# A change to a kernel

A Trainium2 kernel in Tile for eight cores. Each change is traced through the code before it is run; then its result is given, and at the end why.

## The inputs

From the reference program:

~~~python
kernel_name = 'mk_pixart_seq_d1_seqx_r4_915f68'
~~~

The reference program's inputs, by name, type and shape, before any split over the cores:

~~~text
x: bfloat16 [4, 512, 256]
cond_1024: bfloat16 [4, 256]
ctx_768: bfloat16 [4, 512, 192]
L0_xcond_ln1_w: bfloat16 [256]
L0_xcond_ln1_b: bfloat16 [256]
L0_xcond_g1_w: bfloat16 [256, 256]
L0_xcond_g1_b: bfloat16 [256]
L0_xcond_b1_w: bfloat16 [256, 256]
L0_xcond_b1_b: bfloat16 [256]
L0_xcond_ln2_w: bfloat16 [256]
L0_xcond_ln2_b: bfloat16 [256]
L0_xcond_g2_w: bfloat16 [256, 256]
L0_xcond_g2_b: bfloat16 [256]
L0_xcond_b2_w: bfloat16 [256, 256]
L0_xcond_b2_b: bfloat16 [256]
L0_xcond_sa_wq: bfloat16 [256, 1024]
L0_xcond_sa_wkv: bfloat16 [256, 2048]
L0_xcond_sa_wo: bfloat16 [1024, 256]
L0_xcond_sa_bo: bfloat16 [256]
L0_xcond_ca_lnc_w: bfloat16 [192]
L0_xcond_ca_lnc_b: bfloat16 [192]
L0_xcond_ca_wq: bfloat16 [256, 1024]
L0_xcond_ca_wkv: bfloat16 [192, 2048]
L0_xcond_ca_wo: bfloat16 [1024, 256]
L0_xcond_ca_bo: bfloat16 [256]
L0_xcond_ff_w1: bfloat16 [256, 1024]
L0_xcond_ff_b1: bfloat16 [1024]
L0_xcond_ff_w2: bfloat16 [1024, 256]
L0_xcond_ff_b2: bfloat16 [256]
~~~

## The kernel

This version passes the check below. Parts that the changes do not touch are left out, as marked.

~~~python
import contextlib
import numpy as np
import ml_dtypes
import concourse.bass as bass
from concourse import mybir
from concourse.replica_groups import (
    get_dma_mask_from_physical,
    logical_to_physical_core_id,
)
BF = mybir.dt.bfloat16
F32 = mybir.dt.float32
AF = mybir.ActivationFunctionType
ALU = mybir.AluOpType
AX = mybir.AxisListType
ET = mybir.EngineType
POOL = ET.Pool
N, D, H, DH, DC, M = 512, 256, 16, 64, 192, 512
EPS = 1e-5
W = "L0_xcond_"
BATCH = ("core_a", "core_b")
SUM_MIN, SUM_MAX = 1e-30, 1e30
def input_shard_spec():
    return {
        "x": (BATCH, None, None),
        "cond_1024": (BATCH, None),
        "ctx_768": (BATCH, None, None),
    }
def _tables():
    inv = 1.0 / 10000.0 ** (np.arange(0, DH, 2, dtype=np.float32) / DH)
    ang = inv[:, None] * np.arange(N, dtype=np.float32)[None, :]
    cos = np.repeat(np.cos(ang), 2, axis=0)
    sin = np.repeat(np.sin(ang), 2, axis=0)
    sin[0::2] *= -1.0
    tab = np.stack([np.tile(cos, (2, 1)), np.tile(sin, (2, 1))], axis=1)
    return np.concatenate([tab, tab[:, :, :256]], axis=2).astype(ml_dtypes.bfloat16)
class Slot:
    def __init__(self, tag):
        self.tag, self.users, self.t = tag, [], None
class Op:
    pass
class Plan:
    def __init__(self, slots):
        self.ops, self.nslots, self.key, self.pos = [], slots, "start", {}
    def at_pos(self, key, pos):
        self.key = key
        self.pos.setdefault(key, pos)
    def sub(self, build):
        keep, self.ops = self.ops, []
        build()
        made, self.ops = self.ops, keep
        return made
    def op(self, eng, dur, fn, deps=(), alloc=(), free=(), at=0.0, rows=128):
        o = Op()
        o.engs, o.durs = (eng, dur) if isinstance(eng, tuple) else ((eng,), (dur,))
        o.fn, o.at, o.key, o.rows = fn, at, self.key, rows
        o.deps = [d for d in deps if d is not None]
        o.alloc, o.free, o.idx = list(alloc), list(free), len(self.ops)
        for s in o.free:
            s.users.append(o)
        self.ops.append(o)
        return o
    @staticmethod
    def run(o, second=False):
        if len(o.engs) > 1:
            o.fn(o.engs[1 if second else 0])
        else:
            o.fn()
    def emit(self, order):
        assert sorted(i if i >= 0 else -1 - i for i in order) == list(range(len(self.ops)))
        for i in order:
            self.run(self.ops[i if i >= 0 else -1 - i], i < 0)
def kernel(tc, ins, outs):
    nc = tc.nc
    w = lambda n: ins[W + n]
    PE, DVE, ACT, PL, SP = nc.tensor, nc.vector, nc.scalar, nc.gpsimd, nc.sync
    ENG = {"PE": PE, "DVE": DVE, "ACT": ACT, "POOL": PL, "SP": SP}
# ... lines 77 to 80 left out
    SBN = {"P": 3, "PT": 4, "rp": 3, "ra": 3, "rb": 3}
    PSUM = {"sm": 5, "o": 1, "mx": 2}
    P = Plan(dict(PSUM, **SBN))
    with contextlib.ExitStack() as es:
        cst = es.enter_context(tc.sbuf_pool(name="cst", bufs=1))
        pr = es.enter_context(tc.sbuf_pool(name="pr", bufs=1))
        ps = es.enter_context(tc.psum_pool(name="ps", bufs=1))
        def take(slot, shape, dt, name):
            slot.t = ps.tile(shape, dt, tag=slot.tag, name=name, bufs=PSUM[slot.tag])
            return slot.t
        def buf(slot, shape, name):
            slot.t = pr.tile(shape, BF, tag=slot.tag, name=name, bufs=SBN[slot.tag])
            return slot.t
        uid = [0]
        def sb(shape, dt, name):
            uid[0] += 1
            return cst.tile(shape, dt, name=f"{name}_{uid[0]}")
# ... lines 98 to 102 left out
        last_ld = []
        def ld(pairs, nbytes, at=0.0, chain=True):
            before = last_ld[-1:]
            def fn():
                for out, src in pairs:
                    SP.dma_start(out=out, in_=src)
            o = op("SP", max(nbytes / 345e3, 0.4 * len(pairs)), fn, before, at=at)
            if chain:
                last_ld.append(o)
            return op("NET", 1.75, lambda: None, [o])
        tile_ = lambda name, shape: cst.tile(shape, BF, name=name)
# ... lines 114 to 119 left out
        for i, nm in enumerate(["ln1_w", "ln1_b", "g1_b", "b1_b"]):
# ... lines 121 to 141 left out
        tabq = tile_("tabq", [128, 2, 256])
# ... lines 143 to 158 left out
        for i, nm in enumerate(["ln2_w", "ln2_b", "g2_b", "b2_b", "ca_lnc_w", "ca_lnc_b"]):
# ... lines 160 to 172 left out
        wo, cwo = tile_("wo", [128, 8, D]), tile_("cwo", [128, 8, D])
        cwq = tile_("cwq", [128, 2, 1024])
# ... lines 175 to 192 left out
        onec = cst.tile([128, 1], BF, name="onec")
        PL.memset(onec[:], 1.0)
        mhalf = cst.tile([128, 4], F32, name="mhalf")
        PL.memset(mhalf[:], -0.5)
        gat = [cst.tile([128, 8, D], BF, name=f"gat{g}") for g in range(2)]
        PL.memset(gat[0][:], 0.0)
        PL.memset(gat[1][:], 0.0)
        vaug = [cst.tile([128, 4, H, 65], BF, name=f"vaug{i}") for i in range(2)]
# ... lines 201 to 203 left out
        def open_gather():
            coll.append(
                es.enter_context(
                    tc.collective(replica_groups=[list(range(8))], shared_outs=[t[:] for t in gat], sems=2)
                )
            )
        def ktiles(dd):
            return [(kt, min(128, dd - kt * 128)) for kt in range(2)]
        def arms():
            for arm in tc.SwitchCoreId([POOL]):
                base, r = arm.logical - arm.logical % 8, arm.logical % 8
                yield arm, r, lambda k: logical_to_physical_core_id(base + k, arm.node_id_4) % 128
        def send_out(g, src):
            for arm, r, phys in arms():
                mask = lambda k: get_dma_mask_from_physical(phys(k), phys(0))
# ... lines 219 to 229 left out
        def copy(eng, out, in_):
            if eng == "ACT":
                ACT.activation(out, in_, AF.Copy)
            else:
                ENG[eng].tensor_copy(out, in_)
        def swapped(src, dd, t, eng, dur, dep, parts):
            res = []
            for c0, c1 in parts:
                def fn(eng=eng, c0=c0, c1=c1):
                    for kt, kn in ktiles(dd):
                        o = t[0:kn, kt, c0:c1].rearrange("k (i two) -> k i two", two=2)
                        i = src[0:kn, kt, c0:c1].rearrange("k (i two) -> k i two", two=2)
                        for e in range(2):
                            copy(eng, o[:, :, e], i[:, :, 1 - e])
                d = 4 * (0.06 + dur * (c1 - c0) / 512)
                res.append(op(eng, (d, d) if isinstance(eng, tuple) else d, fn, [dep]))
            return res
        def mod_cols(i, dep):
            cols = cst.tile([128, 2, 8], F32, name=f"cols{i}")
            ac = cst.tile([128, 2, 2], F32, name=f"ac{i}")
            s = Slot("mx")
            def tr():
                pt = take(s, [128, 2, 512], BF, "pt")
                for t in range(2):
                    PE.transpose(pt[:, t, 0:8], prm[i][:, t * 128 : (t + 1) * 128], ident[0:8, 0:8])
            o1 = op("PE", 0.1, tr, dep, alloc=[s])
            def cp():
                DVE.tensor_copy(cols[:], s.t[:, :, 0:8])
                if i == 0:
                    DVE.tensor_copy(ccol[:], cols[:, :, 0])
            o2 = op("DVE", 0.25, cp, [o1], free=[s])
            return cols, ac, o2
        ccol = cst.tile([128, 2], BF, name="ccol")
        def mod_ac(i, cols, ac, base, deps, dep):
            s2 = Slot("mx")
            def mm():
                g = take(s2, [128, 512], F32, "modp")
                first = True
                for j in range(2):
                    for dt in range(2):
                        for kt in range(2):
                            PE.matmul(
                                g[:, j * 2 + dt : j * 2 + dt + 1],
                                mods[2 * i + j][:, kt, dt * 128 : (dt + 1) * 128],
                                ccol[:, kt : kt + 1],
                                start=first,
                                stop=kt == 1,
                                skip_group_check=True,
                            )
                            first = False
            o3 = op("PE", 0.25, mm, deps + [dep], alloc=[s2])
            g1 = cst.tile([128, 2], F32, name=f"g1c{i}")
            def cols_fn():
                g = s2.t
                DVE.scalar_tensor_tensor(g1[:], cols[:, :, base + 2], 1.0, g[:, 0:2], ALU.add, ALU.add)
                DVE.tensor_tensor(ac[:, 0, :], g1[:], cols[:, :, base], ALU.mult)
                DVE.tensor_tensor(ac[:, 1, :], g1[:], cols[:, :, base + 1], ALU.mult)
                DVE.tensor_tensor(ac[:, 1, :], ac[:, 1, :], cols[:, :, base + 3], ALU.add)
                DVE.tensor_tensor(ac[:, 1, :], ac[:, 1, :], g[:, 2:4], ALU.add)
            return op("DVE", 0.65, cols_fn, [o3] + deps, free=[s2])
        def norm_t(src, nt, dd, ac, acop, dstT, off, deps, first=False):
            mv = sb([128, nt, 2], F32, "mv")
            rs = sb([128, nt], F32, "rs")
            xh = sb([128, nt, dd], BF, "xh")
            st_ops = []
            st = sb([128, nt, 6], F32, "st6")
            for t0 in range(0, nt, 2):
                ts = range(t0, min(t0 + 2, nt))
                def stats(ts=ts):
                    for t in ts:
                        DVE.bn_stats(st[:, t, :], src[:, t, :])
                    for t in ts:
                        DVE.bn_aggr(mv[:, t, :], st[:, t, :])
                st_ops.append(op("DVE", 0.09 + 0.41 * len(ts), stats, [deps[t] for t in ts]))
            def rstd():
                PL.tensor_scalar(rs[:], mv[:, :, 1], EPS, None, ALU.add)
                PL.tensor_tensor(rs[:], rs[:], mhalf[:, 0:nt], ALU.pow)
            o_rs = op("POOL", 0.5 + 0.165 * nt, rstd, st_ops)
            s = Slot("mx")
            trs = []
            for t in range(nt):
                def xhat(eng, t=t):
                    ENG[eng].tensor_scalar(
                        xh[:, t, :], src[:, t, :], mv[:, t, 0:1], rs[:, t : t + 1], ALU.subtract, ALU.mult
                    )
                ox = op("DVE", 0.29, lambda f=xhat: f("DVE"), [o_rs]) if first else op(("DVE", "POOL"), (0.3, 1.2), xhat, [o_rs])
                trs.append(ox)
            def tr():
                p = take(s, [128, 2, 512], BF, "ptr")
                for t in range(nt):
                    for dt, n in ktiles(dd):
                        PE.transpose(p[0:n, dt, t * 128 : (t + 1) * 128], xh[:, t, dt * 128 : dt * 128 + n], ident[:])
            o_tr = op("PE", 0.12 * nt, tr, trs if first else trs + [acop], alloc=[s])
            res = []
            for dt, n in ktiles(dd):
                def ev(eng, dt=dt, n=n):
                    o_, i_ = dstT[0:n, dt, off : off + nt * 128], s.t[0:n, dt, 0 : nt * 128]
                    sc, sh = ac[0:n, 0, dt : dt + 1], ac[0:n, 1, dt : dt + 1]
                    if eng == "ACT":
                        ACT.activation(o_, i_, AF.Identity, bias=sh, scale=sc)
                    else:
                        DVE.tensor_scalar(o_, i_, sc, sh, ALU.mult, ALU.add)
                res.append(op(("ACT", "DVE"), (0.23 + nt * 0.11, 0.15 + nt * 0.08), ev, [o_tr, acop], free=[s]))
            return res
        def rope_pe(i, wt, wops, aT, aops, tab, off, n, out, wdep, tdep):
            res = []
            per = 512 // (2 * n) if n < 512 else 0
            for c0 in range(0, 2, max(per, 1)):
# ... lines 338 to 340 left out
                for s0 in range(0, 2, 2 if per else 1):
                    ss = [0, 1] if per else [s0]
                    sl = Slot("sm")
                    def mm(ss=ss, cs=cs, sl=sl):
                        p = take(sl, [128, len(cs), len(ss), n], F32, "pproj")
                        for c in cs:
# ... lines 347 to 358 left out
                    )
                    def mul(ss=ss, cs=cs, sl=sl, sa=sa):
                        if ss[0] == 0:
                            buf(sa, [128, 1024], "rp")
                        m = len(cs)
                        o = sa.t[:, 0 : 2 * m * n].rearrange("p (c s n) -> p c s n", c=m, s=2)
                        tb = tab[:, ss[0] : ss[0] + len(ss), off : off + n]
                        if m > 1:
                            tb = tb.rearrange("p (o s) n -> p o s n", o=1).to_broadcast([128, m, len(ss), n])
                            DVE.tensor_tensor(o, sl.t[:], tb, ALU.mult)
                        else:
                            DVE.tensor_tensor(o[:, 0, ss[0] : ss[0] + len(ss)], sl.t[:, 0], tb, ALU.mult)
# ... lines 371 to 374 left out
                def add_fn(eng, cs=cs, sa=sa):
                    m = len(cs)
                    o = sa.t[:, 0 : 2 * m * n].rearrange("p (c s n) -> p c s n", c=m, s=2)
                    ENG[eng].tensor_tensor(out[:, cs[0] : cs[0] + m, :], o[:, :, 0], o[:, :, 1], ALU.add)
                w_ = n * len(cs) / 512
                res.append(op(("DVE", "POOL"), (0.06 + 0.275 * w_, 0.07 + 1.05 * w_), add_fn, muls, free=[sa]))
            return res if len(res) == 2 else res * 2
        def rope_dma(i, wt, aT, aops, tab, off, n, out, wdep, tdep):
            f = n / 512
            sa, sr = Slot("ra"), Slot("rb")
# ... lines 385 to 387 left out
                def mm(c=c, sl=sl):
                    p = take(sl, [128, 512], F32, "pproj")
                    j = 2 * i + c
                    for kt in range(2):
                        PE.matmul(
                            p[:, 0:n], wt[:, kt, j * 128 : (j + 1) * 128], aT[:, kt, off : off + n], start=kt == 0, stop=kt == 1
                        )
                o1 = op("PE", 0.45 * f, mm, list(aops) + wdep, alloc=[sl])
                def evac(eng, c=c, sl=sl):
                    if c == 0:
                        buf(sa, [128, 2, 512], "ra")
                    copy(eng, sa.t[:, c, 0:n], sl.t[:, 0:n])
                evs.append(op(("ACT", "DVE"), (0.05 + 0.43 * f, 0.06 + 0.54 * f), evac, [o1] + evs, free=[sl], alloc=[] if c else [sa]))
            def swap():
                buf(sr, [128, 2, 512], "rb")
                o = sr.t[:].rearrange("(q two) c n -> two q c n", two=2)
                a = sa.t[:].rearrange("(q two) c n -> two q c n", two=2)
                for e in range(2):
                    SP.dma_start(out=o[e][:, :, 0:n], in_=a[1 - e][:, :, 0:n])
# ... lines 407 to 417 left out
            return [o6, o6]
        def v_proj(wt, aT, aops, va, hf):
            res = []
            for kt4 in range(4):
                s = Slot("mx")
                def mm(kt4=kt4, s=s):
                    p = take(s, [128, 512], F32, "pv")
                    for kt in range(2):
                        PE.matmul(
                            p[:],
                            aT[:, kt, kt4 * 128 : (kt4 + 1) * 128],
                            wt[:, kt, 1024 + hf * 512 : 1536 + hf * 512],
                            start=kt == 0,
                            stop=kt == 1,
                        )
                o1 = op("PE", 0.44, mm, aops, alloc=[s])
                res.append(
                    op(
                        ("ACT", "DVE"), (0.48, 0.6),
                        lambda eng, kt4=kt4, s=s: copy(
                            eng, va[:, kt4, hf * 8 : hf * 8 + 8, 0:64], s.t[:].rearrange("p (h d) -> p h d", d=64)
                        ),
                        [o1], free=[s],
                    )
                )
            return res
        last_exp, all_tr, norms = [], [], []
        def attend(i, q, qoff, k, va, vops, oT, deps, exact, pieces, rc=None):
            sP = Slot("P")
            nm = sb([128, 4], F32, "nm")
            exps = []
            for c in range(2):
                ss = [Slot("sm") for e in range(2)]
                def mm(c=c, ss=ss):
                    for e in range(2):
                        r = slice(e * 64, e * 64 + 64)
                        s = take(ss[e], [128, 512], F32, "smax")
                        PE.matmul(s[:], q[r, c, qoff : qoff + 128], k[r, c, :], start=True, stop=True)
                o1 = op("PE", 0.22, mm, deps[c], alloc=ss, rows=64)
                for e in range(2):
                    h = 2 * c + e
                    d = o1
                    if exact:
                        def red(h=h, s=ss[e]):
                            DVE.tensor_reduce(nm[:, h : h + 1], s.t[:], axis=AX.X, op=ALU.max, negate=True)
                        d = op("DVE", 0.6, red, [o1], free=[ss[e]])
                    def ex(h=h, s=ss[e]):
                        if h == 0:
                            buf(sP, [128, 4, 512], "P")
                        ACT.activation(sP.t[:, h, :], s.t[:], AF.Exp, bias=nm[:, h : h + 1] if exact else 0.0)
                    exps.append(
                        op("ACT", 0.575 if exact else 0.48, ex, [d] + exps[:1], alloc=[] if h else [sP], free=[ss[e]])
                    )
            last_exp.extend(exps)
            so, sT = Slot("o"), Slot("PT")
            pvs, trs = [], []
            for x in range(pieces):
                hs = range(x * 4 // pieces, (x + 1) * 4 // pieces)
                def tr(x=x, hs=hs):
                    if x == 0:
                        buf(sT, [128, 16, 128], "PT")
                    SP.dma_start_transpose(
                        out=sT.t[:, hs[0] * 4 : hs[-1] * 4 + 4, :],
                        in_=sP.t[:, hs[0] : hs[-1] + 1, :].rearrange("p h n -> p (h n)"),
                    )
# ... lines 483 to 499 left out
                pvs.append(
                    op("PE", 0.13 * len(hs), pv, [t2] + list(vops[i // 2]) + pvs[-1:], alloc=[] if x else [so], free=[sT])
                )
            if rc is None:
                rc = sb([128, 4, 1], F32, "rc")[:]
            on = sb([128, 4, 64], BF, "on")
            def norm():
                DVE.reciprocal(rc, so.t[:, :, 64:65])
                DVE.tensor_tensor(on[:], so.t[:, :, 0:64], rc.to_broadcast([128, 4, 64]), ALU.mult)
            o3 = op("DVE", 0.52, norm, pvs, free=[so])
            norms.append(o3)
            sp = Slot("mx")
            def tr2():
                po = take(sp, [128, 1024], BF, "po")
                for c in range(2):
                    PE.transpose(po[:, c * 128 : (c + 1) * 128], on[:, 2 * c : 2 * c + 2, :], ident[:])
# ... lines 516 to 520 left out
            )
        def out_proj(oT, wot, deps):
            s = Slot("mx")
            def mm():
                y = take(s, [128, 512], F32, "y")
                for c in range(8):
                    PE.matmul(y[:, 0:256], oT[:, c, :], wot[:, c, :], start=c == 0, stop=c == 7)
            return s, op("PE", 0.88, mm, deps, alloc=[s])
# ... lines 529 to 531 left out
            def warm(s=s):
                p = take(s, [128, 512], F32, "warm")
                for e in range(2):
                    PE.matmul(p[:], gat[0][:, 0, 0:128], gat[0][:, 0:2, :], start=True, stop=True)
            op("PE", 0.44, warm, alloc=[s], free=[s], at=2.4)
        P.at_pos("start", -10)
        cols0, ac1, oc0 = mod_cols(0, [L_prm, L_id])
        aco1 = mod_ac(0, cols0, ac1, 1, [oc0], L_mod)
        aT = cst.tile([128, 2, N], BF, name="aT")
        aops = norm_t(x_in, 4, D, ac1, aco1, aT, 0, L_x, True)
        kr = [sb([128, 2, N], BF, "kr") for _ in range(4)]
        cka = sb([128, 8, N], BF, "cka")
        ckr = [cka[:, 2 * i : 2 * i + 2, :] for i in range(4)]
        qr = [sb([128, 2, 256], BF, "qr") for _ in range(4)]
        wks = cst.tile([128, 2, 256], BF, name="wks")
        wqs = cst.tile([128, 2, 256], BF, name="wqs")
        P.at_pos("swap", -9)
        NPE = 1
        wkso = swapped(wkv, D, wks, ("ACT", "DVE"), 0.25, L_k[0], [(0, 256 * NPE)])
        wqso = swapped(wq, D, wqs, ("ACT", "DVE"), 0.25, L_q[0], [(0, 256 * NPE)])
        k_o, q_o, v_o = [], [], []
# ... lines 553 to 564 left out
        cols1, ac2, oc1 = mod_cols(1, [L_prm1])
        cac = cst.tile([128, 2, 2], F32, name="cac")
        def cac_fn():
            for i in range(2):
                DVE.tensor_copy(cac[:, i, :], cols1[:, :, 4 + i])
        oca = op("DVE", 0.2, cac_fn, [oc1])
        aco2 = mod_ac(1, cols1, ac2, 0, [oc0, oc1], L_mod2)
        cT = cst.tile([128, 2, N], BF, name="cT")
        DVE.memset(cT[64:128, 1, :], 0.0)
        cops = norm_t(ctx_in, 4, DC, cac, oca, cT, 0, [L_ctx] * 4)
        cwqs = cst.tile([128, 2, 1024], BF, name="cwqs")
        P.at_pos("cwqs", 4.5)
        cwqso = swapped(cwq, D, cwqs, "POOL", 0.33, L_cwq, [(0, 512), (512, 1024)])
        ck_o, cv_o = [], []
        for i in range(4):
            P.at_pos(f"ckr{i}", 4 + i)
            ck_o.append(rope_dma(i, cwkv, cT, cops, tabc, 0, N, ckr[i], [L_cw[0]], L_tc))
        for hf in range(2):
            P.at_pos(f"vctx{hf}", 6 + hf)
            cv_o.append(v_proj(cwkv, cT, cops + [L_cw[1]], vaug[1], hf))
        xb = cst.tile([128, 2, D], F32, name="xb")
        x1 = cst.tile([128, 2, D], F32, name="x1")
        x1b = cst.tile([128, 2, D], F32, name="x1b")
        x2 = cst.tile([128, 2, D], F32, name="x2")
        x2b = cst.tile([128, 2, D], F32, name="x2b")
        bT = [cst.tile([128, 2, 128], BF, name=f"bT{g}") for g in range(2)]
        fT = [cst.tile([128, 2, 128], BF, name=f"fT{g}") for g in range(2)]
        hT = [cst.tile([128, 8, 128], BF, name=f"hT{g}") for g in range(2)]
        def badd(out, in_, i, deps):
            return op(
                ("POOL", "DVE"), (0.63, 0.34), lambda eng: ENG[eng].tensor_tensor(out, in_, bo[:, i, :], ALU.add), deps + [L_bo]
            )
        def resid(out, s, other, deps):
            return op("DVE", 0.34, lambda: DVE.tensor_tensor(out, s.t[:, 0:256], other, ALU.add), deps, free=[s])
        P.at_pos("xb", 3.0)
        xbo = [badd(xb[:, t, :], x_in[:, t, :], 0, [L_x[0]]) for t in range(2)]
        b_ops, x1bo = [], []
        for g in range(2):
            oT = sb([128, 8, 128], BF, "oT")
            ous = []
            for i in range(4):
                u = g * 4 + i
                dep = [[k_o[i][c], q_o[i][c]] for c in range(2)]
                P.at_pos(f"att{u}", u)
                ous.append(attend(i, qr[i], g * 128, kr[i], vaug[0], v_o, oT, dep, True, 1))
            P.at_pos(f"out{g}", g * 4 + 3.3)
            s, yo = out_proj(oT, wo, ous + [L_wo])
            xo = resid(x1[:, g, :], s, xb[:, g, :], [yo, xbo[g]])
            x1bo.append(badd(x1b[:, g, :], x1[:, g, :], 1, [xo]))
            b_ops.append(norm_t(x1[:, g : g + 1], 1, D, ac1, aco1, bT[g], 0, [xo]))
        rcs = cst.tile([128, 32, 1], F32, name="rcs")
        cqa = [sb([128, 8, 128], BF, "cqa") for g in range(2)]
        cqs = [[t[:, 2 * i : 2 * i + 2, :] for i in range(4)] for t in cqa]
        coT = [sb([128, 8, 128], BF, "oT") for g in range(2)]
        fin = [sb([128, D], BF, "fin") for g in range(2)]
        def cross_out(g, ous, tail=()):
            s, yo = out_proj(coT[g], cwo, list(ous) + [L_cwo])
            xo = resid(x2[:, g, :], s, x1b[:, g, :], [yo, x1bo[g]])
            xb2 = badd(x2b[:, g, :], x2[:, g, :], 2, [xo])
            return norm_t(x2[:, g : g + 1], 1, D, ac2, aco2, fT[g], 0, [xo]), xb2
        def ffn(g, fo, xb2, exps):
            gel = []
            for m in range(2):
                s = Slot("sm")
                def mb(m=m, s=s):
                    p = take(s, [128, 4, 128], F32, "pf")
                    PE.matmul(p[:], fb1[:, m, :], sel[:], start=True, stop=False, skip_group_check=True)
                o0 = op("PE", 0.22, mb, exps + [L_fb], alloc=[s], rows=4)
                def mm(m=m, s=s):
                    for mm_ in range(4):
                        c = slice((m * 4 + mm_) * 128, (m * 4 + mm_ + 1) * 128)
                        for kt in range(2):
                            PE.matmul(
                                s.t[:, mm_, :], fw1[:, kt, c], fT[g][:, kt, :], start=False, stop=kt == 1,
                                skip_group_check=True,
                            )
                o1 = op("PE", 0.48, mm, list(fo) + [o0, L_f1])
                gel.append(
                    op(
                        "ACT", 0.48,
                        lambda m=m, s=s: ACT.activation(hT[g][:, m * 4 : m * 4 + 4, :], s.t[:], AF.Gelu),
                        [o1] + exps, free=[s],
                    )
                )
            s = Slot("mx")
            def mm2():
                y = take(s, [128, 512], F32, "yf")
                for k in range(8):
                    PE.matmul(y[:, 0:256], hT[g][:, k, :], fw2[:, k, :], start=k == 0, stop=k == 7)
            return resid(fin[g][:], s, x2b[:, g, :], [op("PE", 0.88, mm2, gel + [L_f2], alloc=[s]), xb2])
        f_ops, x2bo = [], []
        norms.clear()
        for g in range(2):
            ous = []
            for i in range(4):
                u = 8 + g * 4 + i
                P.at_pos(f"rope{u}", u - 1.6)
                cqo = rope_pe(
                    i, (cwq, cwqs), cwqso[i // 2], bT[g], b_ops[g], tabq[:, :, g * 128 : g * 128 + 128], 0, 128, cqs[g][i],
                    [L_cwq], None,
                )
                P.at_pos(f"att{u}", u)
                dep = [ck_o[i] + cqo] * 2
                rc = rcs[:, g * 16 + i * 4 : g * 16 + i * 4 + 4, :]
                ous.append(
                    attend(i, cqs[g][i], 0, ckr[i], vaug[1], cv_o, coT[g], dep, False, 2 if u == 15 else 1, rc)
                )
            P.at_pos(f"out{2 + g}", 8 + g * 4 + 3.3)
            fo, xb2 = cross_out(g, ous)
            f_ops.append(fo)
            x2bo.append(xb2)
        P.at_pos("flag", 15.6)
        I32 = mybir.dt.int32
        bad = [sb([128, 32], F32, "bad"), sb([128, 32], BF, "bad")]
        flag = cst.tile([1, 1], I32, name="flag")
        flag_v = []
        r32 = rcs[:].rearrange("p n o -> p (n o)")
        def chk():
            DVE.tensor_scalar(bad[0][:], r32, 1.0 / SUM_MIN, None, ALU.is_gt)
            DVE.scalar_tensor_tensor(bad[1][:], r32, 1.0 / SUM_MAX, bad[0][:], ALU.is_lt, ALU.add)
        c1 = op("DVE", 0.3, chk, norms)
        s_f = Slot("mx")
        def cnt():
            take(s_f, [128, 512], F32, "cnt")
            PE.matmul(s_f.t[0:1, 0:32], onec[:], bad[1][:], start=True, stop=True)
        c2 = op("PE", 0.03, cnt, [c1], alloc=[s_f])
        c3 = op(
            "DVE", 0.1,
            lambda: DVE.tensor_reduce(flag[:], s_f.t[0:1, 0:32], axis=AX.X, op=ALU.max), [c2], free=[s_f],
        )
        c4 = op(
            "NET", 0.4, lambda: flag_v.append(nc.values_load(flag[0:1, 0:1], min_val=0, max_val=128)), [c3],
        )
        P.at_pos("gather", 15.5)
        opn = op("POOL", 1.0, open_gather, all_tr)
        def redo_heads(g):
            with tc.For_i(0, 8, 1) as j:
                p = pr.tile([128, 16, 128], BF, tag="P", name="P", bufs=SBN["P"])
                pT = pr.tile([128, 16, 128], BF, tag="PT", name="PT", bufs=SBN["PT"])
                on = rdo[0]
                kq = [p[:, a:b, :].rearrange("p a n -> p (a n)") for a, b in ((8, 12), (12, 13))]
                for t, src in zip(kq, (cka, cqa[g])):
                    DVE.tensor_copy(t, src[:, bass.ds(j, 1), :].rearrange("p o n -> p (o n)"))
                o = take(Slot("o"), [128, 4, 65], F32, "o")
                for e in range(2):
                    r = slice(e * 64, e * 64 + 64)
                    st = take(Slot("sm"), [128, 512], F32, "smax")
                    PE.matmul(st[:], kq[1][r, :], kq[0][r, :], start=True, stop=True)
                    DVE.tensor_reduce(rdo[1][:, e : e + 1], st[:], axis=AX.X, op=ALU.max, negate=True)
                    row = p[:, 4 * e : 4 * e + 4, :].rearrange("p a n -> p (a n)")
                    ACT.activation(row, st[:], AF.Exp, bias=rdo[1][:, e : e + 1])
                    pt = take(Slot("mx"), [128, 4, 128], BF, "pt4")
                    for kt in range(4):
                        PE.transpose(pt[:, kt, :], p[:, 4 * e + kt, :], ident[:])
                    DVE.tensor_copy(pT[:, 4 * e : 4 * e + 4, :], pt[:])
                    for kt in range(4):
                        va = vaug[1][:, kt, bass.ds(j * 2 + e, 1), :].rearrange("p o n -> p (o n)")
                        PE.matmul(
                            o[:, e, :], pT[:, 4 * e + kt, :], va, start=kt == 0, stop=kt == 3, skip_group_check=True
                        )
                DVE.reciprocal(rdo[2][:], o[:, 0:2, 64:65])
                DVE.tensor_tensor(on[:], o[:, 0:2, 0:64], rdo[2][:].to_broadcast([128, 2, 64]), ALU.mult)
                po = take(Slot("mx"), [128, 1024], BF, "po")
                PE.transpose(po[:, 0:128], on[:].rearrange("p e d -> p (e d)"), ident[:])
                DVE.tensor_copy(coT[g][:, bass.ds(j, 1), :], po[:, 0:128].rearrange("p (o n) -> p o n", o=1))
        rdo = [sb([128, 2, 64], BF, "on"), sb([128, 2], F32, "nm"), sb([128, 2, 1], F32, "rc")]
        def redo():
            for g in range(2):
                P.op("PE", 1.0, lambda g=g: redo_heads(g))
                fo, xb2 = cross_out(g, [])
                if g == 0:
                    ffn(g, fo, xb2, [])
        def redo_if():
            steps = P.sub(redo)
            with tc.If(flag_v[0] > 0):
                for o in steps:
                    P.run(o)
        P.at_pos("ffn0", 16)
        fo = ffn(0, f_ops[0], x2bo[0], list(last_exp))
        P.at_pos("if", 16.1)
        chk_op = op("NET", 0.4, redo_if, [c4, fo, opn] + f_ops[1] + [x2bo[1]])
        P.at_pos("ffn1", 17)
        fins = [fo, ffn(1, f_ops[1], x2bo[1], [chk_op] + list(last_exp))]
# ... lines 748 to 751 left out
            def store(g=g):
                dst = outs[0].rearrange("b (h g t) d -> g t (b h) d", h=2, g=2)
                for b in range(2):
                    SP.dma_start(out=dst[g][:, 4 * b : 4 * b + 4], in_=gat[g][:, 4 * b : 4 * b + 4, :])
            op("SP", 3.0, store, [arr])
        P.emit(ORDER)
ORDER = [
    0, 1, 2, 3, 5, 4, 7, 54, 6, 9, 8, 56, 11, 10, 13, 67, 12, 57, 15, 14, 68, 17, 55, 16, 77, 19, 61, 18, 69, 78,
    63, 58, 64, 21, 62, 20, 65, 73, 52, 72, 71, 23, 51, 22, 70, 60, 66, 74, 24, 27, 59, 75, -77, 53, 79, 84, 80, 25,
    28, 81, 85, 89, 31, 82, 26, 86, 83, 95, 90, 29, 32, 104, 87, 96, 92, -92, 105, 171, 97, 37, -89, 30, 106, 98,
    93, 236, 107, 33, 163, 94, -102, 38, 239, 113, 99, 34, 110, 241, 237, 108, 165, 100, 244, 238, 109, 235, 242,
    240, 124, 234, 166, 245, -115, 122, 243, 35, 102, 115, -112, 123, 167, 125, -165, 309, 116, 314, 310, -113, 43,
    36, 157, 317, 311, 161, 117, 44, -104, 315, 133, 318, 39, 312, 131, 118, 162, -159, 316, 170, 132, 168, 246,
    -120, 40, 159, 134, 169, 313, 120, 160, 153, 126, 257, -138, 247, 154, 252, 121, 135, 127, 142, 253, 149, 319,
    136, 155, 260, 150, 258, 254, 180, 151, 255, 261, 45, 259, 138, 320, 181, 256, 47, 140, 46, 152, 325, 141, 326,
    156, -130, 262, -144, 48, 327, 328, 248, -147, 329, 330, 249, -129, 144, 331, 263, 49, 250, 145, 321, 333, 332,
    -131, -252, 334, 41, 322, 50, -140, 268, 147, 148, 264, 271, 335, 42, 269, 273, 172, 265, 270, 323, 274, 266,
    272, -174, 276, 284, 336, 275, -268, 285, 277, 289, -175, 287, 324, 278, 286, 292, 337, 288, -176, 290, 293,
    341, 338, 291, -177, 342, 279, 339, 294, 344, 346, 343, 177, -341, 349, 345, 347, 280, 350, -179, 295, 179, 357,
    281, 348, 191, 358, 282, 351, 211, 192, 360, 296, 359, -284, 193, 361, 297, 209, 194, 298, 352, 210, 362, -300,
    195, 197, 232, 212, 363, 300, 233, 213, -216, 196, 365, 364, 353, 301, 214, 366, 303, 182, 354, 367, 230, 304,
    198, 228, 231, 302, 199, 200, 229, -217, 305, 355, 184, 201, -184, 368, 356, 306, 202, -308, 185, -309, 226,
    203, 186, 188, 427, 227, -207, 217, 412, 204, 187, 428, 369, 413, 382, 205, 429, 218, 370, -415, 430, 189, 219,
    433, 431, 383, 371, 220, -208, 434, 384, -373, 397, 432, 190, 373, 435, 398, 221, 436, -400, 385, 208, 388, 386,
    374, 224, 376, 389, 375, 415, 387, -226, 222, 437, 377, 390, 418, 416, -224, 391, 420, 378, 400, 419, 379, 438,
    417, -382, -381, 401, 403, 421, 439, 402, 392, 496, 405, 440, 466, 404, 497, 441, 481, 467, -499, 406, 393, 422,
    482, -469, 499, 394, 502, -484, 500, 451, 504, 395, 423, 407, 452, 501, 396, 505, 503, 424, -454, 484, 485, 487,
    486, 425, 508, 408, 506, -427, 489, 454, 488, 409, 509, 455, 457, 490, 456, 410, 469, 458, -412, 507, 459, 442,
    470, 460, 471, 491, 510, 443, 472, 445, 444, 473, 511, 474, 446, 461, 492, -448, 475, 528, 493, 512, 531, 513,
    494, 462, -496, 476, 448, 463, 450, -450, 464, 529, -466, 527, 477, 530, 532, 478, 523, 533, 479, 524, 480, 525,
    514, 526, 534, 515, 517, -517, 518, 535, 519, 520, 521, -523, 536, 545, 537, 540, 541, 546, 538, 542, 539, 543,
    547, 544, 548, 549, 550,
]
~~~

## The check

Each version is built for the chip and then run in the instruction-level simulator with its race detector on. The run must end, and the outputs must be finite and agree with the reference within bounds. A version can fail by a data race, a semaphore race, a deadlock, NaN or inf, wrong values, a read of memory that it has not written, or a refusal by the build. The simulator fills memory that was never written with NaN and refuses most reads of bytes that still belong to an earlier tile. Tile gives a tile its slot at its first write; tiles of one tag take their slots in the order in which the code first writes them, while other ready work may be reordered; a deadlock over slots is found when the kernel is built. The race detector takes semaphore waits and drains, with what follows from them, as order. Queue order serves between TensorE's matmuls and transposes, except in the row-tile case below; on another engine it does not order a compute instruction's write after an earlier compute instruction's read, whatever the distance. It also counts as data races, when nothing orders them, two engines on one PSUM bank and 32-partition quadrant, reads included; two matmuls from different row tiles of one tiling mode into one bank and quadrant; and two Pool instructions in which different Q7 cores both read or both write the same 16 partitions, the cores being counted from each operand's start partition. A wait on an engine's compute instruction covers its earlier compute instructions. Most reads of SBUF or PSUM bytes last written under another tensor's name are refused, padding included.

## Change 1, to the kernel above

~~~diff
--- before.py
+++ after.py
@@ -442,9 +442,9 @@
                 )
             return res
         last_exp, all_tr, norms = [], [], []
-        def attend(i, q, qoff, k, va, vops, oT, deps, exact, pieces, rc=None):
+        def attend(i, q, qoff, k, va, vops, oT, deps, sample, pieces, rc):
             sP = Slot("P")
-            nm = sb([128, 4], F32, "nm")
+            nm = sb([128, 4], F32, "nm") if sample else None
             exps = []
             for c in range(2):
                 ss = [Slot("sm") for e in range(2)]
@@ -457,16 +457,17 @@
                 for e in range(2):
                     h = 2 * c + e
                     d = o1
-                    if exact:
+                    if sample:
                         def red(h=h, s=ss[e]):
-                            DVE.tensor_reduce(nm[:, h : h + 1], s.t[:], axis=AX.X, op=ALU.max, negate=True)
-                        d = op("DVE", 0.6, red, [o1], free=[ss[e]])
+                            some = s.t[:].rearrange("p (n f) -> p n f", f=4)[:, :, 0]
+                            DVE.tensor_reduce(nm[:, h : h + 1], some, axis=AX.X, op=ALU.max, negate=True)
+                        d = op("DVE", 0.22, red, [o1], free=[ss[e]])
                     def ex(h=h, s=ss[e]):
                         if h == 0:
                             buf(sP, [128, 4, 512], "P")
-                        ACT.activation(sP.t[:, h, :], s.t[:], AF.Exp, bias=nm[:, h : h + 1] if exact else 0.0)
+                        ACT.activation(sP.t[:, h, :], s.t[:], AF.Exp, bias=nm[:, h : h + 1] if sample else 0.0)
                     exps.append(
-                        op("ACT", 0.575 if exact else 0.48, ex, [d] + exps[:1], alloc=[] if h else [sP], free=[ss[e]])
+                        op("ACT", 0.575 if sample else 0.48, ex, [d] + exps[:1], alloc=[] if h else [sP], free=[ss[e]])
                     )
             last_exp.extend(exps)
             so, sT = Slot("o"), Slot("PT")
@@ -500,8 +501,6 @@
                 pvs.append(
                     op("PE", 0.13 * len(hs), pv, [t2] + list(vops[i // 2]) + pvs[-1:], alloc=[] if x else [so], free=[sT])
                 )
-            if rc is None:
-                rc = sb([128, 4, 1], F32, "rc")[:]
             on = sb([128, 4, 64], BF, "on")
             def norm():
                 DVE.reciprocal(rc, so.t[:, :, 64:65])
@@ -539,10 +538,12 @@
         aco1 = mod_ac(0, cols0, ac1, 1, [oc0], L_mod)
         aT = cst.tile([128, 2, N], BF, name="aT")
         aops = norm_t(x_in, 4, D, ac1, aco1, aT, 0, L_x, True)
-        kr = [sb([128, 2, N], BF, "kr") for _ in range(4)]
+        ka = sb([128, 8, N], BF, "ka")
+        kr = [ka[:, 2 * i : 2 * i + 2, :] for i in range(4)]
         cka = sb([128, 8, N], BF, "cka")
         ckr = [cka[:, 2 * i : 2 * i + 2, :] for i in range(4)]
-        qr = [sb([128, 2, 256], BF, "qr") for _ in range(4)]
+        qa = sb([128, 8, 256], BF, "qa")
+        qr = [qa[:, 2 * i : 2 * i + 2, :] for i in range(4)]
         wks = cst.tile([128, 2, 256], BF, name="wks")
         wqs = cst.tile([128, 2, 256], BF, name="wqs")
         P.at_pos("swap", -9)
@@ -582,13 +583,15 @@
         for hf in range(2):
             P.at_pos(f"vctx{hf}", 6 + hf)
             cv_o.append(v_proj(cwkv, cT, cops + [L_cw[1]], vaug[1], hf))
+        rcs = cst.tile([128, 64, 1], F32, name="rcs")
         xb = cst.tile([128, 2, D], F32, name="xb")
         x1 = cst.tile([128, 2, D], F32, name="x1")
         x1b = cst.tile([128, 2, D], F32, name="x1b")
         x2 = cst.tile([128, 2, D], F32, name="x2")
         x2b = cst.tile([128, 2, D], F32, name="x2b")
         bT = [cst.tile([128, 2, 128], BF, name=f"bT{g}") for g in range(2)]
-        fT = [cst.tile([128, 2, 128], BF, name=f"fT{g}") for g in range(2)]
+        fTa = cst.tile([128, 2, 2, 128], BF, name="fTa")
+        fT = [fTa[:, g] for g in range(2)]
         hT = [cst.tile([128, 8, 128], BF, name=f"hT{g}") for g in range(2)]
         def badd(out, in_, i, deps):
             return op(
@@ -598,21 +601,21 @@
             return op("DVE", 0.34, lambda: DVE.tensor_tensor(out, s.t[:, 0:256], other, ALU.add), deps, free=[s])
         P.at_pos("xb", 3.0)
         xbo = [badd(xb[:, t, :], x_in[:, t, :], 0, [L_x[0]]) for t in range(2)]
-        b_ops, x1bo = [], []
+        b_ops, x1bo, oTs = [], [], []
         for g in range(2):
             oT = sb([128, 8, 128], BF, "oT")
+            oTs.append(oT)
             ous = []
             for i in range(4):
                 u = g * 4 + i
                 dep = [[k_o[i][c], q_o[i][c]] for c in range(2)]
                 P.at_pos(f"att{u}", u)
-                ous.append(attend(i, qr[i], g * 128, kr[i], vaug[0], v_o, oT, dep, True, 1))
+                ous.append(attend(i, qr[i], g * 128, kr[i], vaug[0], v_o, oT, dep, True, 1, rcs[:, 4 * u : 4 * u + 4, :]))
             P.at_pos(f"out{g}", g * 4 + 3.3)
             s, yo = out_proj(oT, wo, ous + [L_wo])
             xo = resid(x1[:, g, :], s, xb[:, g, :], [yo, xbo[g]])
             x1bo.append(badd(x1b[:, g, :], x1[:, g, :], 1, [xo]))
             b_ops.append(norm_t(x1[:, g : g + 1], 1, D, ac1, aco1, bT[g], 0, [xo]))
-        rcs = cst.tile([128, 32, 1], F32, name="rcs")
         cqa = [sb([128, 8, 128], BF, "cqa") for g in range(2)]
         cqs = [[t[:, 2 * i : 2 * i + 2, :] for i in range(4)] for t in cqa]
         coT = [sb([128, 8, 128], BF, "oT") for g in range(2)]
@@ -653,7 +656,6 @@
                     PE.matmul(y[:, 0:256], hT[g][:, k, :], fw2[:, k, :], start=k == 0, stop=k == 7)
             return resid(fin[g][:], s, x2b[:, g, :], [op("PE", 0.88, mm2, gel + [L_f2], alloc=[s]), xb2])
         f_ops, x2bo = [], []
-        norms.clear()
         for g in range(2):
             ous = []
             for i in range(4):
@@ -665,7 +667,7 @@
                 )
                 P.at_pos(f"att{u}", u)
                 dep = [ck_o[i] + cqo] * 2
-                rc = rcs[:, g * 16 + i * 4 : g * 16 + i * 4 + 4, :]
+                rc = rcs[:, 4 * u : 4 * u + 4, :]
                 ous.append(
                     attend(i, cqs[g][i], 0, ckr[i], vaug[1], cv_o, coT[g], dep, False, 2 if u == 15 else 1, rc)
                 )
@@ -675,7 +677,7 @@
             x2bo.append(xb2)
         P.at_pos("flag", 15.6)
         I32 = mybir.dt.int32
-        bad = [sb([128, 32], F32, "bad"), sb([128, 32], BF, "bad")]
+        bad = [sb([128, 64], F32, "bad"), sb([128, 64], BF, "bad")]
         flag = cst.tile([1, 1], I32, name="flag")
         flag_v = []
         r32 = rcs[:].rearrange("p n o -> p (n o)")
@@ -686,59 +688,87 @@
         s_f = Slot("mx")
         def cnt():
             take(s_f, [128, 512], F32, "cnt")
-            PE.matmul(s_f.t[0:1, 0:32], onec[:], bad[1][:], start=True, stop=True)
+            PE.matmul(s_f.t[0:1, 0:64], onec[:], bad[1][:], start=True, stop=True)
         c2 = op("PE", 0.03, cnt, [c1], alloc=[s_f])
         c3 = op(
             "DVE", 0.1,
-            lambda: DVE.tensor_reduce(flag[:], s_f.t[0:1, 0:32], axis=AX.X, op=ALU.max), [c2], free=[s_f],
+            lambda: DVE.tensor_reduce(flag[:], s_f.t[0:1, 0:64], axis=AX.X, op=ALU.max), [c2], free=[s_f],
         )
         c4 = op(
             "NET", 0.4, lambda: flag_v.append(nc.values_load(flag[0:1, 0:1], min_val=0, max_val=128)), [c3],
         )
         P.at_pos("gather", 15.5)
         opn = op("POOL", 1.0, open_gather, all_tr)
-        def redo_heads(g):
+        def redo_heads(kall, va, put_q):
             with tc.For_i(0, 8, 1) as j:
                 p = pr.tile([128, 16, 128], BF, tag="P", name="P", bufs=SBN["P"])
                 pT = pr.tile([128, 16, 128], BF, tag="PT", name="PT", bufs=SBN["PT"])
-                on = rdo[0]
-                kq = [p[:, a:b, :].rearrange("p a n -> p (a n)") for a, b in ((8, 12), (12, 13))]
-                for t, src in zip(kq, (cka, cqa[g])):
-                    DVE.tensor_copy(t, src[:, bass.ds(j, 1), :].rearrange("p o n -> p (o n)"))
+                on, nm, rc = rdo
+                k, q = p[:, 8:12, :].rearrange("p a n -> p (a n)"), p[:, 12, :]
+                DVE.tensor_copy(k, kall[:, bass.ds(j, 1), :].rearrange("p o n -> p (o n)"))
+                put_q(j, q, p)
                 o = take(Slot("o"), [128, 4, 65], F32, "o")
                 for e in range(2):
                     r = slice(e * 64, e * 64 + 64)
                     st = take(Slot("sm"), [128, 512], F32, "smax")
-                    PE.matmul(st[:], kq[1][r, :], kq[0][r, :], start=True, stop=True)
-                    DVE.tensor_reduce(rdo[1][:, e : e + 1], st[:], axis=AX.X, op=ALU.max, negate=True)
+                    PE.matmul(st[:], q[r, :], k[r, :], start=True, stop=True)
+                    DVE.tensor_reduce(nm[:, e : e + 1], st[:], axis=AX.X, op=ALU.max, negate=True)
                     row = p[:, 4 * e : 4 * e + 4, :].rearrange("p a n -> p (a n)")
-                    ACT.activation(row, st[:], AF.Exp, bias=rdo[1][:, e : e + 1])
+                    ACT.activation(row, st[:], AF.Exp, bias=nm[:, e : e + 1])
                     pt = take(Slot("mx"), [128, 4, 128], BF, "pt4")
                     for kt in range(4):
                         PE.transpose(pt[:, kt, :], p[:, 4 * e + kt, :], ident[:])
                     DVE.tensor_copy(pT[:, 4 * e : 4 * e + 4, :], pt[:])
                     for kt in range(4):
-                        va = vaug[1][:, kt, bass.ds(j * 2 + e, 1), :].rearrange("p o n -> p (o n)")
+                        v = va[:, kt, bass.ds(j * 2 + e, 1), :].rearrange("p o n -> p (o n)")
                         PE.matmul(
-                            o[:, e, :], pT[:, 4 * e + kt, :], va, start=kt == 0, stop=kt == 3, skip_group_check=True
+                            o[:, e, :], pT[:, 4 * e + kt, :], v, start=kt == 0, stop=kt == 3, skip_group_check=True
                         )
-                DVE.reciprocal(rdo[2][:], o[:, 0:2, 64:65])
-                DVE.tensor_tensor(on[:], o[:, 0:2, 0:64], rdo[2][:].to_broadcast([128, 2, 64]), ALU.mult)
+                DVE.reciprocal(rc[:], o[:, 0:2, 64:65])
+                DVE.tensor_tensor(on[:], o[:, 0:2, 0:64], rc[:].to_broadcast([128, 2, 64]), ALU.mult)
                 po = take(Slot("mx"), [128, 1024], BF, "po")
                 PE.transpose(po[:, 0:128], on[:].rearrange("p e d -> p (e d)"), ident[:])
-                DVE.tensor_copy(coT[g][:, bass.ds(j, 1), :], po[:, 0:128].rearrange("p (o n) -> p o n", o=1))
+                DVE.tensor_copy(oTs[0][:, bass.ds(j, 1), :], po[:, 0:128].rearrange("p (o n) -> p o n", o=1))
         rdo = [sb([128, 2, 64], BF, "on"), sb([128, 2], F32, "nm"), sb([128, 2, 1], F32, "rc")]
+        def run_now(build):
+            for o in P.sub(build):
+                P.run(o)
         def redo():
-            for g in range(2):
-                P.op("PE", 1.0, lambda g=g: redo_heads(g))
-                fo, xb2 = cross_out(g, [])
-                if g == 0:
-                    ffn(g, fo, xb2, [])
+            with tc.For_i(0, 2, 1) as g:
+                mine = lambda t: t[:, bass.ds(g, 1), :].rearrange("p o n -> p (o n)")
+                def self_q(j, q, p):
+                    c = qa[:, bass.ds(j, 1), bass.ds(g * 128, 128)]
+                    DVE.tensor_copy(q, c.rearrange("p o n -> p (o n)"))
+                def cross_q(j, q, p):
+                    sm = take(Slot("sm"), [128, 2, 128], F32, "pproj")
+                    for i, wt in enumerate((cwq, cwqs)):
+                        for kt in range(2):
+                            PE.matmul(
+                                sm[:, i, :], wt[:, kt, bass.ds(j * 128, 128)], bT[0][:, kt, :], start=kt == 0, stop=kt == 1
+                            )
+                    DVE.tensor_tensor(p[:, 14:16, :], sm[:], tabq[:, :, bass.ds(g * 128, 128)], ALU.mult)
+                    DVE.tensor_tensor(q, p[:, 14, :], p[:, 15, :], ALU.add)
+                def middle():
+                    s, yo = out_proj(oTs[0], wo, [])
+                    resid(x1[:, 0, :], s, mine(xb), [])
+                    badd(x1b[:, 0, :], x1[:, 0, :], 1, [])
+                    norm_t(x1[:, 0:1], 1, D, ac1, aco1, bT[0], 0, [None])
+                def end():
+                    s, yo = out_proj(oTs[0], cwo, [])
+                    resid(x2[:, 0, :], s, x1b[:, 0, :], [])
+                    badd(mine(x2b), x2[:, 0, :], 2, [])
+                    norm_t(x2[:, 0:1], 1, D, ac2, aco2, bT[0], 0, [None])
+                redo_heads(ka, vaug[0], self_q)
+                run_now(middle)
+                redo_heads(cka, vaug[1], cross_q)
+                run_now(end)
+                DVE.tensor_copy(
+                    fTa[:, bass.ds(g, 1), :, :].rearrange("p o k n -> p (o k n)"), bT[0][:].rearrange("p k n -> p (k n)")
+                )
+            run_now(lambda: ffn(0, [], None, []))
         def redo_if():
-            steps = P.sub(redo)
             with tc.If(flag_v[0] > 0):
-                for o in steps:
-                    P.run(o)
+                redo()
         P.at_pos("ffn0", 16)
         fo = ffn(0, f_ops[0], x2bo[0], list(last_exp))
         P.at_pos("if", 16.1)
@@ -756,29 +786,29 @@
             op("SP", 3.0, store, [arr])
         P.emit(ORDER)
 ORDER = [
-    0, 1, 2, 3, 5, 4, 7, 54, 6, 9, 8, 56, 11, 10, 13, 67, 12, 57, 15, 14, 68, 17, 55, 16, 77, 19, 61, 18, 69, 78,
-    63, 58, 64, 21, 62, 20, 65, 73, 52, 72, 71, 23, 51, 22, 70, 60, 66, 74, 24, 27, 59, 75, -77, 53, 79, 84, 80, 25,
-    28, 81, 85, 89, 31, 82, 26, 86, 83, 95, 90, 29, 32, 104, 87, 96, 92, -92, 105, 171, 97, 37, -89, 30, 106, 98,
-    93, 236, 107, 33, 163, 94, -102, 38, 239, 113, 99, 34, 110, 241, 237, 108, 165, 100, 244, 238, 109, 235, 242,
-    240, 124, 234, 166, 245, -115, 122, 243, 35, 102, 115, -112, 123, 167, 125, -165, 309, 116, 314, 310, -113, 43,
-    36, 157, 317, 311, 161, 117, 44, -104, 315, 133, 318, 39, 312, 131, 118, 162, -159, 316, 170, 132, 168, 246,
-    -120, 40, 159, 134, 169, 313, 120, 160, 153, 126, 257, -138, 247, 154, 252, 121, 135, 127, 142, 253, 149, 319,
-    136, 155, 260, 150, 258, 254, 180, 151, 255, 261, 45, 259, 138, 320, 181, 256, 47, 140, 46, 152, 325, 141, 326,
-    156, -130, 262, -144, 48, 327, 328, 248, -147, 329, 330, 249, -129, 144, 331, 263, 49, 250, 145, 321, 333, 332,
-    -131, -252, 334, 41, 322, 50, -140, 268, 147, 148, 264, 271, 335, 42, 269, 273, 172, 265, 270, 323, 274, 266,
-    272, -174, 276, 284, 336, 275, -268, 285, 277, 289, -175, 287, 324, 278, 286, 292, 337, 288, -176, 290, 293,
-    341, 338, 291, -177, 342, 279, 339, 294, 344, 346, 343, 177, -341, 349, 345, 347, 280, 350, -179, 295, 179, 357,
-    281, 348, 191, 358, 282, 351, 211, 192, 360, 296, 359, -284, 193, 361, 297, 209, 194, 298, 352, 210, 362, -300,
-    195, 197, 232, 212, 363, 300, 233, 213, -216, 196, 365, 364, 353, 301, 214, 366, 303, 182, 354, 367, 230, 304,
-    198, 228, 231, 302, 199, 200, 229, -217, 305, 355, 184, 201, -184, 368, 356, 306, 202, -308, 185, -309, 226,
-    203, 186, 188, 427, 227, -207, 217, 412, 204, 187, 428, 369, 413, 382, 205, 429, 218, 370, -415, 430, 189, 219,
-    433, 431, 383, 371, 220, -208, 434, 384, -373, 397, 432, 190, 373, 435, 398, 221, 436, -400, 385, 208, 388, 386,
-    374, 224, 376, 389, 375, 415, 387, -226, 222, 437, 377, 390, 418, 416, -224, 391, 420, 378, 400, 419, 379, 438,
-    417, -382, -381, 401, 403, 421, 439, 402, 392, 496, 405, 440, 466, 404, 497, 441, 481, 467, -499, 406, 393, 422,
-    482, -469, 499, 394, 502, -484, 500, 451, 504, 395, 423, 407, 452, 501, 396, 505, 503, 424, -454, 484, 485, 487,
-    486, 425, 508, 408, 506, -427, 489, 454, 488, 409, 509, 455, 457, 490, 456, 410, 469, 458, -412, 507, 459, 442,
-    470, 460, 471, 491, 510, 443, 472, 445, 444, 473, 511, 474, 446, 461, 492, -448, 475, 528, 493, 512, 531, 513,
-    494, 462, -496, 476, 448, 463, 450, -450, 464, 529, -466, 527, 477, 530, 532, 478, 523, 533, 479, 524, 480, 525,
-    514, 526, 534, 515, 517, -517, 518, 535, 519, 520, 521, -523, 536, 545, 537, 540, 541, 546, 538, 542, 539, 543,
-    547, 544, 548, 549, 550,
+    0, 1, 2, 3, 5, 4, 7, 57, 6, 9, 8, 54, 11, 10, 13, 67, 12, 56, 15, 14, 68, 17, 58, 16, 77, 19, 61, 18, 69, 78,
+    63, 52, 64, 21, 62, 20, 65, 73, 51, 70, 66, 23, 55, 22, 59, 71, 53, 72, 24, 25, 74, 60, 33, -76, 76, 26, 27, 34,
+    104, 95, -106, 106, 96, 97, 170, 107, 89, 98, -111, 171, 108, 153, 28, 29, 84, 109, 101, 154, 172, 151, 90, 99,
+    122, 30, 152, 79, 85, -175, 123, 37, 155, 175, 100, 111, 113, 80, 156, -92, 92, 31, 114, 38, -113, 81, 93, 86,
+    102, 32, -174, 149, 103, 124, 115, 82, -95, 125, 163, 35, -151, -129, 252, 164, 87, 159, -84, 253, 126, 255,
+    257, 36, -117, 254, 39, 165, 127, 256, 260, -89, 131, 258, 119, 261, 236, 166, 259, 117, -177, 167, 40, 239,
+    132, 237, 241, 129, 262, 238, 118, 130, 234, 133, 242, 240, 244, 235, 140, -135, 245, 142, 181, -142, 243, 41,
+    120, 263, 143, 160, 309, 121, 314, -138, 310, 177, 135, 146, 42, 311, 315, 264, 317, 144, 312, 316, 136, -180,
+    268, 246, 313, 145, 265, 157, 180, 318, 269, 271, 273, -179, 270, 276, 272, 274, 266, 319, 138, 209, 247, 275,
+    211, -268, 147, -140, 277, 182, -211, 158, 184, 148, 212, 278, -184, 320, 248, 215, 224, 185, 249, 284, -189,
+    225, 289, 213, 285, 321, 279, 287, 286, 292, 290, 222, 186, 293, 322, 214, 220, 288, 47, 200, 187, -222, 223,
+    202, 291, -202, 250, -217, 323, 45, 191, -204, 251, 48, 324, 189, 341, 294, 46, 228, 344, 342, 161, -193, 229,
+    -218, 362, 343, -163, 226, 204, 345, 365, 295, 363, 357, 227, 49, 280, 358, 205, 360, -191, 359, 218, 281, 364,
+    230, -220, 43, 366, 296, 50, 207, 361, 282, 44, 346, -207, -284, 231, 325, 297, 367, 193, 349, 347, 298, 232,
+    326, 350, -300, -195, 348, 300, -209, 197, 327, 195, 368, 328, 233, 330, 301, 351, 329, 303, 196, 168, 331, 333,
+    304, 369, 169, 332, 302, 334, 305, 370, -199, 352, 306, 335, -308, 308, 371, 372, 412, 427, 413, 353, -200, 414,
+    336, 428, 382, 354, 415, 418, 383, 416, 355, -430, 420, 337, 419, -385, 397, 338, 417, 398, 356, 339, 421, 430,
+    -341, 433, -400, 431, 373, 432, 434, 400, 435, 374, 422, 403, 376, 401, 436, -376, 405, 377, 385, 404, 402, 378,
+    423, 386, 406, 379, 387, 437, 424, 388, 381, -381, 389, 425, 451, 390, -427, 466, 452, 391, 407, 438, 453, 467,
+    481, 439, 454, 457, 482, 455, 408, 392, 468, 458, -484, 440, 459, 409, 469, 456, -442, 410, 470, 460, -412, 472,
+    471, 496, 473, 484, 474, 497, 393, 485, 498, 475, 486, 461, 487, 394, 502, 489, 395, 488, 396, 499, 490, 476,
+    462, 500, 501, 442, 463, 503, 504, 505, 464, 477, 491, 443, 465, 445, 444, 531, 478, 508, 528, 506, 446, 479,
+    492, -481, 447, 509, 493, 448, 449, -451, 507, 529, 527, 510, 530, 532, 511, 494, 523, 533, 512, -496, -514,
+    524, 525, 514, 526, 534, 515, 517, -517, 518, 535, 519, 520, -522, 522, 536, 545, 537, 540, 541, 546, 538, 542,
+    539, 543, 547, 544, 548, 549, 550,
 ]
~~~

### Trace

1. The diff, hunk by hunk.
- `attend`: `exact` becomes `sample`; `nm` exists only for self heads; `red` takes every fourth score of an "sm" bank; `rc` becomes a required argument.
- `kr` and `qr` become views of `ka` [128,8,512] and `qa` [128,8,256].
- `rcs` moves up and grows to 64 columns; `fT` becomes views of `fTa` [128,2,2,128].
- `oTs` keeps the self output tiles; self calls pass `rcs[:, 4 * u : 4 * u + 4, :]`.
- `norms.clear()` goes; cross calls index `rcs` by `4 * u`.
- `bad`, the count matmul and the reduce go from 32 to 64 columns.
- `redo_heads` is generalised; `redo` is a two-trip device loop holding two eight-trip loops, with tags P, PT, o, sm and mx; `redo_if` traces inside the If.
- `ORDER` is replaced.

2. Sampled maximum. `s.t[:].rearrange("p (n f) -> p n f", f=4)[:, :, 0]` turns 512 columns into 128 at step 4, all inside one bank. `tensor_reduce` on DVE reads fp32 from PSUM and writes `nm[:, h : h + 1]` in SBUF. The Trainium skill (PSUM) lets VectorE read PSUM at element-aligned addresses, and step 4 of fp32 satisfies that. For u=0, h=0, `ex` depends on `red`, and its bias is the same `nm` column. For cross heads `nm` is None, but both uses sit behind `sample`, so None is never indexed.

3. Does a smaller subtracted value alter the result? Numerator and sum come from the same P tile, and the sum is column 64 of `so`. Any per-row shift cancels in `DVE.tensor_tensor(on[:], so.t[:, :, 0:64], rc.to_broadcast(...))`. The row sum is about 1 or more because a sampled maximum contributes exp(0). A large sum means a score far above all 128 samples; `r32 < 1/SUM_MAX` catches sums beyond 1e30, below fp32 overflow. Ordinary scores give the same quotient up to rounding.

4. Are all 64 columns of `rcs` written before `chk`? Self u=0 writes 0:4, u=3 writes 12:16, u=7 writes 28:32; cross u=8 writes 32:36 and u=15 writes 60:64. Sixteen calls times four is 64. `norms` is no longer cleared, so `c1` depends on all sixteen. Counting back from op 550 puts the last attend's norm at 511 and `c1` at 523; the order prints `511, 494, 523`. The tile is created above its first writer, so the names agree.

5. Flag path. `bad[1]` is [128,64] BF, `onec` [128,1], output `[0:1, 0:64]` in one "mx" bank. Each entry is 0 or 1, since a value cannot be both above 1e30 and below 1e-30, so a column sums to at most 128, the `max_val`. The last reader of `s_f` is `c3`, unchanged.

6. Views. `k[r, c, :]` and `q[r, c, qoff : qoff + 128]` index views with three dimensions, as the tiles had. Slices `2 * i : 2 * i + 2` for i=0..3 cover chunks 0..7. `fTa[:, g]` is [128,2,128], which fits both `dstT[0:n, dt, ...]` and `fT[g][:, kt, :]`. The writers in lines 553 to 564 and parts of the rope functions are left out; the printed `out[:, cs[0] : cs[0] + m, :]` accepts a view.

7. `ORDER`. Negative i means op -1-i on its second engine, so `-76` is op 75 and `76` stands beside it. No main op is added or removed: one `red` per self head remains, and redo ops go to the list that `P.sub` swaps in. The tail reads `534, 515, 517, -517, 518, 535, 519, 520, -522, 522, 536, 545, 537`. By the count, 534 and 535 are ffn0's second matmul and residual, 514 to 522 cross_out(1), 536 the If, 537 onward ffn1. So 522 and 521 precede 536, and ffn1 follows. Does a user of a slot come ahead of its `take`? In the tail `-514` (513) precedes 514, 514 precedes 515, and 520 precedes 521 and 522. A full check of all 551 entries is not made here.

8. The redo loop, host side. `redo_if` is itself run by `emit` from inside an op, and `flag_v[0]` was filled by `c4` (526), printed before 536. `run_now` builds a sublist and runs each op on its first engine: `badd` on POOL with SBUF operands only, `xhat` on DVE, `ev` on ACT. `norm_t(..., [None])` passes `deps[t]` = None, which `op` filters. `ffn(0, [], None, [])` makes `list(fo)` empty and filters `xb2`. No None reaches an instruction.

9. Shapes in the loop. j=0, 3, 7 select chunk j of `ka`, one 128-row head pair, and `qa[:, j, g*128 : g*128+128]`, ending at 256 for g=1. Is the rearrange `p o n -> p (o n)` a trouble, with row step 256 and n=128? The `o` extent is 1, so the merged access is 128 contiguous elements; nothing printed shows the view code rejecting it, so it stays a small risk of a build refusal. `p` is 16x128 BF: k in 8:12, q in 12, products in 14:16, probabilities in 0:8. No two overlap, and each part is written in the trip before it is read.

10. `cross_q`. `sm` is 2x128 fp32 = 1 KiB, one bank. For i=0, kt=0 starts and kt=1 stops; then i=1 starts. The second start clears bits of the bank, not data (Trainium skill, PSUM), and the first group is already complete. DVE multiplies one PSUM input by one SBUF input, which is legal. `wt[:, kt, j*128 : j*128+128]` ends at 1024 for j=7; `cwqs` is [128,2,1024], and `tabq` at g=1 ends at 256. POOL never sees `sm`.

11. Slots. A trip first writes sm (cross only), o, sm, mx, sm, mx, mx. "o" has one buffer, held from the first PV matmul to `on`, and nothing else takes "o" in between. The third mx tile, `po`, needs the first `pt`, freed by its DVE copy, which waits for no later tile. `st` is freed after exp. P and PT need one slot each per trip. `middle` takes `y` then `ptr`; `y` is last read by `resid`, which precedes `norm_t`. No cycle over slots appears.

12. Data across trips. With g=0, `middle` writes `x1[:, 0]`, `x1b[:, 0]` and `bT[0]`; the cross loop reads `bT[0]`; `end` writes `x2b[:, 0]` and replaces `bT[0]`, copied to `fTa[:, 0]`. With g=1 the scratch is rewritten, `mine(xb)` reads chunk 1, and x2b and fTa get chunk 1. Main work reading `bT`, `x1b` or `oTs[0]` precedes op 536 in code order, so the tracked dependencies order these rewrites. `ffn(0)` then redoes `fin[0]`, and ffn1 follows with new `fTa[:, 1]`. The inner `copy` into `oTs[0]` covers j=0..7 before `out_proj` reads it.

13. Row tiles. `q[0:64]` and `q[64:128]` write separate `st` tiles, and between their matmuls stand the transposes, which wait for the first tile's exp. The K=128 matmuls in between are full height. DVE and ACT touch a bank only after the matmul that feeds them.

14. Weighing. No certain fault was found. The riskiest new access is the dynamically indexed `qa` slice with its size-1 merge, closed as far as printed by `bass.ds(j, 1)`; nested device loops and the unverified part of `ORDER` are the remaining doubts. For shared bytes, the riskiest is the rewrite of `fTa`, closed by op 536 preceding 537 and the tracked dependencies. The forecast is that the version passes.

Verdict before the run: it passes the check (chance of passing: 77 in 100).

### Result

The version passed the check.

## Why change 1 passed

A near version produced NaN or inf:

~~~text
concourse.bass_interp.WorkerFailure: Worker process crashed during simulation: 2 (exit code 1)
Worker 2 raised bass_rust.NonfiniteError: dt.float32@smax_580_set:[[512, 128], [1, 512]]_acted has 1 nonfinite elements, 0.00152587890625%
~~~

From that version to this one (the hunks that bear on the fault; 2 others are left out):

~~~diff
--- before.py
+++ after.py
@@ -443,6 +443,7 @@
             return res
         last_exp, all_tr, norms = [], [], []
-        def attend(i, q, qoff, k, va, vops, oT, deps, pieces, rc):
+        def attend(i, q, qoff, k, va, vops, oT, deps, sample, pieces, rc):
             sP = Slot("P")
+            nm = sb([128, 4], F32, "nm") if sample else None
             exps = []
             for c in range(2):
@@ -456,10 +457,16 @@
                 for e in range(2):
                     h = 2 * c + e
+                    d = o1
+                    if sample:
+                        def red(h=h, s=ss[e]):
+                            some = s.t[:].rearrange("p (n f) -> p n f", f=4)[:, :, 0]
+                            DVE.tensor_reduce(nm[:, h : h + 1], some, axis=AX.X, op=ALU.max, negate=True)
+                        d = op("DVE", 0.22, red, [o1], free=[ss[e]])
                     def ex(h=h, s=ss[e]):
                         if h == 0:
                             buf(sP, [128, 4, 512], "P")
-                        ACT.activation(sP.t[:, h, :], s.t[:], AF.Exp)
+                        ACT.activation(sP.t[:, h, :], s.t[:], AF.Exp, bias=nm[:, h : h + 1] if sample else 0.0)
                     exps.append(
-                        op("ACT", 0.48, ex, [o1] + exps[:1], alloc=[] if h else [sP], free=[ss[e]])
+                        op("ACT", 0.575 if sample else 0.48, ex, [d] + exps[:1], alloc=[] if h else [sP], free=[ss[e]])
                     )
             last_exp.extend(exps)
@@ -604,5 +611,5 @@
                 dep = [[k_o[i][c], q_o[i][c]] for c in range(2)]
                 P.at_pos(f"att{u}", u)
-                ous.append(attend(i, qr[i], g * 128, kr[i], vaug[0], v_o, oT, dep, 1, rcs[:, 4 * u : 4 * u + 4, :]))
+                ous.append(attend(i, qr[i], g * 128, kr[i], vaug[0], v_o, oT, dep, True, 1, rcs[:, 4 * u : 4 * u + 4, :]))
             P.at_pos(f"out{g}", g * 4 + 3.3)
             s, yo = out_proj(oT, wo, ous + [L_wo])
~~~

The easiest place to break was the self-attention exponential. The starting kernel subtracted the exact row maximum; this version subtracts the maximum of every fourth score: `some = s.t[:].rearrange("p (n f) -> p n f", f=4)[:, :, 0]`, that is 128 of 512 columns, used in `bias=nm[:, h : h + 1] if sample else 0.0`. The shift cancels between numerator and sum, so it need not be the true maximum. It must leave every shifted score below exp's fp32 limit, near 88, and the row's sum finite.

In the hunks shown, the near version lacks `nm`, `red` and that bias. Its message counts 1 nonfinite element of an `smax` tile after the activation: 0.00152587890625% is 1/65536, and 128 x 512 = 65536. The exponential of one raw score therefore overflowed. It is in a self head: cross heads have no bias in either version and stayed finite in the version that passed, and `redo_heads` subtracts the exact maximum.

The simulator stops at such a value, so `chk` and the If could not rescue that run. The sample holds for these scores; for an unsampled score more than about 88 above its row's sample, the same stop would come (not run). The rule comes from the message and the code.

On a chip. No chip run of this version is shown, and a pass in the simulator leaves that open.

The trace in hindsight. The forecast was right. Steps 2 and 3 carry it: the bias is written before use and cancels in the quotient. Step 3 left the margin at "Ordinary scores" and leaned on the flag; a single overflowing exponential stops the simulator before `chk`, so only the sampled shift saves the run. Step 14 ranked the `qa` slice as riskiest and did not name this margin.

Step 11 is false in "A trip first writes sm (cross only), o, sm, mx, sm, mx, mx": `o` is first written by the value matmul, so the order is sm (cross only), sm, mx, o, sm, mx, mx. The conclusion on slots stands.

The result settles the build doubts: the size-1 merge, the nested loops and the unchecked part of `ORDER`. Whether the If branch was taken is not shown.

To carry over. When a softmax's subtracted maximum is dropped or taken from a sample, check that every shifted score stays below exp's overflow limit for the given inputs. A later flag and recomputation do not help where the checker stops at the first nonfinite value.
